# A change to a kernel

A Trainium2 kernel in raw Bass. Each change is traced through the code before it is run; then its result is given, and at the end why.

## The inputs

The reference program's inputs, by name, type and shape:

~~~text
L0_attn_hidden_states: float32 [8, 256, 256]
L0_attn_Wi: float32 [256, 256]
L0_attn_Wf: float32 [256, 256]
L0_attn_Wg: float32 [256, 256]
L0_attn_g_norm_weight: float32 [256]
L0_attn_Wo: float32 [256, 256]
L0_ffn_gate_w: float32 [8, 256]
L0_ffn_router_bias: float32 [8]
L0_ffn_W1: float32 [8, 256, 176]
L0_ffn_W3: float32 [8, 256, 176]
L0_ffn_W2: float32 [8, 176, 256]
L0_ffn_sw1: float32 [352, 256]
L0_ffn_sw3: float32 [352, 256]
L0_ffn_sw2: float32 [256, 352]
L1_attn_Wq: float32 [256, 256]
L1_attn_bq: float32 [256]
L1_attn_Wk: float32 [256, 256]
L1_attn_bk: float32 [256]
L1_attn_Wv: float32 [256, 256]
L1_attn_bv: float32 [256]
L1_attn_Wo: float32 [256, 256]
L1_attn_bo: float32 [256]
L1_ffn_gate_w: float32 [256, 16]
L1_ffn_expert_bias: float32 [16]
L1_ffn_shared_gate_w: float32 [256, 128]
L1_ffn_shared_up_w: float32 [256, 128]
L1_ffn_shared_down_w: float32 [128, 256]
L1_ffn_experts_gate_up: float32 [16, 256, 256]
L1_ffn_experts_down: float32 [16, 128, 256]
~~~

## The kernel

This version passes the check below. Parts that the changes do not touch are left out, as marked.

~~~python
import numpy as np
import concourse.bass as bass
from concourse import mybir
from contextlib import ExitStack
F32 = mybir.dt.float32
F16 = mybir.dt.float16
I32 = mybir.dt.int32
ALU = mybir.AluOpType
ACT = mybir.ActivationFunctionType
AX = mybir.AxisListType
P = 128
HALF = P // 2
D = 256
KD = D // P
# ... lines 15 to 19 left out
B, S = 8, 256
BT = S // P
T = B * S
NTT = T // P
GT = 4
NG = NTT // GT
GW = GT * P
# ... lines 27 to 29 left out
SCORE_SCALE = 0.5
# ... lines 31 to 50 left out
Q = 32
def macaron_kernel(nc, a, out):
    ctx = ExitStack()
    with ctx:
# ... lines 55 to 59 left out
        XT = sb("XT", [P, KD, T])
        XN = sb("XN", [P, NTT, ROW])
        Y2 = sb("Y2", [P, NTT, D])
        ident = sb("ident", [P, P])
        ones = sb("ones", [P, P])
# ... lines 65 to 75 left out
        epsc = sb("epsc", [P, 1])
# ... lines 77 to 80 left out
        for n, m in (("f0", MOE0), ("f1", MOE1)):
            w2 = w2_at[:, :].rearrange("p (k e d) -> p k e d", k=len(m.KH), e=m.E)
            LAYERS[n] = dict(
                m=m,
                router=sb(n + "_router", [P, KD, Q]),
                bias=sb(n + "_bias", [P, m.E]),
                w13=w13_at[:, 0:KD * m.E * 2 * m.H].rearrange("p (k e h) -> p k e h", k=KD, e=m.E),
                w2=[w2[0:kp, k] for k, kp in enumerate(m.KH)],
# ... lines 89 to 92 left out
        hw = {n: sb("h_" + n, [P, KD, D]) for n in ("wf", "wi", "wg", "wo")}
        hnorm = sb("h_norm", [P, KD])
# ... lines 95 to 99 left out
        st = sb("st", [P, NTT, 6])
        mv = sb("mv", [P, NTT, 2])
        sd = sb("sd", [P, NTT])
        rs = sb("rs", [P, NTT])
        shift = sb("shift", [P, NTT])
        wts = sb("wts", [P, 2, NTT])
        slots = sb("slots", [P, 2, NTT], I32)
# ... lines 107 to 129 left out
        f_score = c(NTT * MAXE)
        f_sel = c(GT * MAXE)
        f_tmp = c(GT * MAXE)
        f_all = c(NTT * MAXE)
        f_oh = [c(NTT * MAXE), c(NTT * MAXE)]
# ... lines 135 to 137 left out
        f_top = c(2, NTT)
        f_sum = c(NTT)
        f_slotf = c(2, NTT)
# ... lines 141 to 172 left out
        f_sg = [c(GW) for _ in range(2)]
        HTS = 9
        f_HT = c(HTS, GW)
        c = Carve()
        g_keep = [c(GW) for _ in range(KD)]
        g_in = [c(GW) for _ in range(KD)]
        g_si = [c(GW) for _ in range(KD)]
        g_t1 = [c(GW) for _ in range(KD)]
        g_o = [c(GW) for _ in range(KD)]
# ... lines 182 to 187 stand in the diff
        c = Carve()
        c.at = tiles_at
        qT = c(2, KD, S)
        kT = c(2, KD, S)
        vv = c(2, BT, D)
        pm = [c(2, S) for _ in range(2)]
        pT = [c(2, S) for _ in range(2)]
        fT = c(2, KD, S)
        mx = [c(2) for _ in range(2)]
# ... lines 197 to 199 left out
        bank = [ctx.enter_context(nc.psum_tensor(f"bank{i}", [P, 512], F32)) for i in range(8)]
        x_rows = nc.dram_tensor("slot_rows", (MAXE * SPACE, ROW), F32, kind="Internal").ap()
        y_slots = nc.dram_tensor("result_slots", (MOE1.TILES * P, D), F32, kind="Internal").ap()
        y_rows = {n: nc.dram_tensor(n + "_result_rows", (2 * T + L["m"].TILES * P, D), F32, kind="Internal").ap()
# ... lines 204 to 206 left out
        order = [("const", [(ident, a["ident"]), (ones, a["ones"]), (ones16, a["ones16"]),
                            (before16, a["before16"]), (iota, a["iota"]),
                            (tokens16, a["tokens16"]), (spare, a["spare"])])]
        for n in ("f0", "h", "f1", "a"):
            if n in LAYERS:
                L = LAYERS[n]
                order.append((n + "_router", [(L["router"][:, :, 0:L["m"].E], a[n + "_router"]), (L["bias"], a[n + "_bias"])]))
                order.append((n + "_shared", [(L["s1"], a[n + "_s1"]), (L["s3"], a[n + "_s3"]), (L["s2"], a[n + "_s2"])]))
                k0 = 0
                w2 = []
                for k, kp in enumerate(L["m"].KH):
                    w2.append((L["w2"][k], a[n + "_w2"][k0:k0 + kp]))
                    k0 += kp
                order.append((n + "_experts", [(L["w13"], a[n + "_w13"])] + w2))
            elif n == "h":
                order.append(("h", [(hw[k], a["h_" + k]) for k in hw] + [(hnorm, a["h_norm"])]))
            else:
                order.append(("a", [(aw[k], a["a_" + k]) for k in aw]
                              + [(abq, a["a_bq"]), (abk, a["a_bk"]), (abv, a["a_bv"]), (abo, a["a_bo"])]))
        for name, parts in order:
            loads[name] = (sem("in_" + name), 16 * len(parts))
        def load_now(eng, name):
            for dst, src in dict(order)[name]:
                full = dst[tuple(slice(None) for _ in dst.shape)]
# ... lines 231 to 252 left out
        UNITS = [(0, 2), (2, 4), (4, 6), (6, 8), (8, 12), (12, 16)]
        def stage(number, kind, prev):
            nd = BY_DVE[kind]
            copies = 2 * NG
            totals = dict(stats=NTT, aggr=NG, stdev=NG, rstd=NG, xn_dve=NG * nd, xn_act=NG * (GT - nd),
                          xT_psum=copies, xT=copies)
            mixes = kind in LAYERS
            if kind == "a":
                totals |= {k: len(UNITS) for k in ("aggr", "stdev", "rstd")}
            if kind != "h":
                totals["shift"] = totals["rstd"]
            lists = {}
            if mixes:
                m = LAYERS[kind]["m"]
                nk, tiles = len(m.KS), m.TILES
                totals |= dict(combined1=NTT, slotted=NG, rows_out=16 * 2 * NTT, rl_psum=NG, rl_copied=NG, lg_psum=NG, scored=NG,
                               route=ROUTE_STEPS + 3 * (tiles // 4), both=NG, carried=NG, pos_psum=NG, listed=1, list_psum=1, experts=1, starts=1,
                               up=NG * nk, silu=NG * nk, hid=NG * nk, down=NTT, shared_added=NTT)
                if prev is None:
                    totals |= dict(ends=1, filled=16 * m.E)
                totals |= dict(dest=tiles // 4)
                totals |= {k: tiles for k in ("r_xT_psum", "r_xT", "r_up", "r_silu", "r_hid", "r_hT_psum",
                                              "r_hT", "r_down", "r_y")}
                lists = dict(row_in=[16 * rows_due(m, tiles - 1, q) for q in range(R)], y_out=[16 * turns(tiles, q) for q in range(R)],
# ... lines 277 to 284 stand in the diff
                totals |= {k: B * HEADS for k in ("mx", "nm", "ri", "pT_psum")}
                totals |= dict(pT0=B * KD, pT1=B * KD)
            got = {k: count(k, n) for k, n in totals.items()}
            got |= {k: [count(f"{k}{q}", n) for q, n in enumerate(each)] for k, each in lists.items()}
            got |= dict(kind=kind, prev=prev, mixes=mixes, nd=nd, x_new=count(f"x_new{number % 2}", NTT))
            return got
        stages, prev = [], None
        kinds = ["f0", "h", "f0", "f1", "a", "f1"]
        for number, kind in enumerate(kinds):
            prev = stage(number, kind, prev)
            stages.append(prev)
# ... lines 296 to 298 left out
        def early(s):
            return s["prev"] is not None and s["prev"]["kind"] == "a"
# ... lines 301 to 307 left out
            return (h // 4, h % 4) if h >= 0 else (-1, 0)
        out_stored = sem("out_stored")
        def normalised(eng, s, g, t):
            nd = s["nd"]
            if t < nd:
                eng.wait_ge(*s["xn_dve"](nd * g + t + 1))
            else:
                eng.wait_ge(*s["xn_act"]((GT - nd) * g + t - nd + 1))
        HELD = {"f0": 2, "f1": NG}
# ... lines 317 to 323 stand in the diff
            return not known(j) or j >= n
        def sequences(body):
            for b in range(B):
                body(b, b % 2)
        def before(b, c):
            return (b, c - 1) if c else (b - 1, KD - 1)
        block = ctx.enter_context(nc.Block())
        @block.sync
        def _(sp):
# ... lines 333 to 348 left out
            for n, s in enumerate(stages):
# ... lines 350 to 353 left out
                if s["prev"] is None:
# ... lines 355 to 362 left out
                def starts(which, first, n, at):
                    _, got = nc.values_load_multi_w_load_instructions(
                        f_start[0:1, which, first:first + n], engines=(mybir.EngineType.SP,), min_val=0,
                        max_val=E * SPACE - P,
                        skip_runtime_bounds_check_because="the vector engine has limited them to the regions")
                    for k in range(n):
                        rows[which][first + k] = got[k]
                def load_rows(j):
# ... lines 371 to 374 left out
                    if j == 0:
                        if s["prev"] is None:
                            sp.wait_ge(*s["filled"](16 * E))
                        sp.wait_ge(*s["rows_out"](16 * 2 * NTT))
# ... lines 379 to 395 left out
                first = y_rows[s["kind"]][0:T, :].rearrange("(u t p) d -> u p t d", t=2, p=P)
                second = y_rows[s["kind"]][T:2 * T, :].rearrange("(u t p) d -> u p t d", t=2, p=P)
                for u in range(2 * NG):
                    sp.dma_start(XN[:, 2 * u:2 * u + 2, 0:D], first[u]).then_inc(s["y_in"][u].sem, 16)
                    sp.dma_start(Y2[:, 2 * u:2 * u + 2, :], second[u]).then_inc(s["y_in"][u].sem, 16)
                if s["prev"] is None:
# ... lines 402 to 414 left out
        def _(pool):
            for n in LAYERS:
                pool.memset(LAYERS[n]["router"][:, :, :], 0.0).then_inc(routers_set, 1)
            pool.memset(epsc[:, :], EPS).then_inc(eps_set, 1)
# ... lines 419 to 422 left out
            def in_turn(s, g, t):
                if early(s) and g == 0:
                    pool.wait_ge(*s["prev"]["s_psum"](12 + t))
# ... lines 426 to 437 left out
            for n, s in enumerate(stages):
# ... lines 439 to 457 left out
                if follows and follows["kind"] == "a":
                    for b in range(B):
                        span = slice(BT * b, BT * (b + 1))
# ... lines 461 to 465 left out
        def _(act):
            act.wait_ge(eps_set, 1)
            act.activation(unused[:, :], epsc[:, :], ACT.Sqrt)
            def stdev(s, g):
                act.wait_ge(*s["aggr"](g + 1))
                act.activation(sd[:, bass.ds(g * GT, GT)], mv[:, bass.ds(g * GT, GT), 1], ACT.Sqrt,
                               bias=epsc[:, :]).then_inc(s["stdev"].sem, 1)
            def normalise(s, g):
                act.wait_ge(*s["shift"](g + 1))
                for i in range(GT * g + s["nd"], GT * (g + 1)):
                    act.activation(XN[:, i, 0:D], X[:, i, :], ACT.Identity, scale=rs[:, i:i + 1],
                                   bias=shift[:, i:i + 1]).then_inc(s["xn_act"].sem, 1)
            def unit_stdev(s, n):
                first, end = UNITS[n]
                act.wait_ge(*s["aggr"](n + 1))
                act.activation(sd[:, first:end], mv[:, first:end, 1], ACT.Sqrt, bias=epsc[:, :]).then_inc(s["stdev"].sem, 1)
            def unit_normalise(s, n):
                act.wait_ge(*s["shift"](n + 1))
                for i in range(*UNITS[n]):
                    act.activation(XN[:, i, 0:D], X[:, i, :], ACT.Identity, scale=rs[:, i:i + 1],
                                   bias=shift[:, i:i + 1]).then_inc(s["xn_act"].sem, 1)
            def copy_pair(s, g, h, b):
                act.wait_ge(*s["xT_psum"](2 * g + h + 1))
                at = (GT * g + 2 * h) * P
                act.activation(XT[:, :, at:at + 2 * P], bank[b][:, :].rearrange("p (k n) -> p k n", k=KD),
                               ACT.Copy).then_inc(s["xT"].sem, 1)
            def copy_pairs(s, g, banks):
                copy_pair(s, g, 0, banks[0])
                copy_pair(s, g, 1, banks[1])
            def logits(s, g):
                act.wait_ge(*s["rl_psum"](g + 1))
                act.activation(lgT, logits_bank(s, g)[:, 0:P], ACT.Copy).then_inc(s["rl_copied"].sem, 1)
            def score(s, g):
                E = LAYERS[s["kind"]]["m"].E
                act.wait_ge(*s["lg_psum"](g + 1))
                act.activation(f_score[:, g * GT * E:(g + 1) * GT * E].rearrange("p (t e) -> p t e", e=E),
                               scores_bank(s, g)[:, 0:P].rearrange("p (t q) -> p t q", q=Q)[:, :, 0:E],
                               ACT.Sigmoid).then_inc(s["scored"].sem, 1)
            def mixture(s):
# ... lines 505 to 507 left out
                def shared_silu(n):
# ... lines 509 to 512 left out
                    act.activation(f_sg[n % 2][0:kp, :], bank[2 + n % 2][0:kp, :], ACT.Silu).then_inc(s["silu"].sem, 1)
                if not early(s):
                    stdev(s, 0)
                    normalise(s, 0)
                for g in range(EARLY if early(s) else 0, NG):
# ... lines 518 to 522 left out
                    if g == 0 and nk > 1:
                        stdev(s, g + 1)
# ... lines 525 to 527 left out
                    if g + 1 < NG and not (g == 0 and nk > 1):
                        stdev(s, g + 1)
# ... lines 530 to 538 left out
                def xT(j):
# ... lines 540 to 543 left out
                    act.activation(xsT[q % 2], bank[q % 2][:, 0:D].rearrange("p (k n) -> p k n", k=KD),
                                   ACT.Copy).then_inc(s["r_xT"].sem, 1)
                def silu(j):
# ... lines 547 to 550 left out
                    act.activation(sg[q % 2][:, 0:m.H], bank[2 + q % 2][:, 0:m.H], ACT.Silu).then_inc(s["r_silu"].sem, 1)
                def y(j):
# ... lines 553 to 556 left out
                    act.activation(ys[q], bank[6 + q % 2][:, 0:D], ACT.Copy).then_inc(s["r_y"].sem, 1)
                def full_tile(j):
                    silu(j)
                    xT(j + 2)
                    if j >= 2:
                        y(j - 2)
                def split_pair(a):
# ... lines 564 to 567 left out
                    if b + 2 < m.TILES:
                        xT(a + 2)
                        xT(b + 2)
                    y(a - 1)
                xT(0)
                xT(1)
                for j in range(m.FULL):
                    full_tile(j)
                for a in range(m.FULL, m.TILES, 2):
                    split_pair(a)
                y(m.TILES - 2)
                y(m.TILES - 1)
# ... lines 580 to 631 stand in the diff
                    act.wait_ge(*s["q_psum"](b + 1))
                    for c in range(KD):
                        act.activation(qT[:, side, c, :], bank[1][:, c * S:(c + 1) * S], ACT.Identity,
                                       bias=abq[:, c:c + 1]).then_inc(s["q"].sem, 1)
                def keys(b, side):
                    act.wait_ge(*s["k_psum"](b + 1))
                    for c in range(KD):
                        act.activation(kT[:, side, c, :], bank[1][:, c * S:(c + 1) * S], ACT.Identity,
                                       bias=abk[:, c:c + 1]).then_inc(s["k"].sem, 1)
                def exps(b, c):
                    for h in range(2):
# ... lines 643 to 646 left out
                        for q in range(BT):
                            act.activation(pm[h][:, q, :], bank[2 + h][:, q * S:(q + 1) * S], ACT.Exp,
                                           scale=SCORE_SCALE, bias=nm[h][:, q:q + 1],
                                           accum_out=sm[h][:, q:q + 1]).then_inc(s["exp"].sem, 1)
                def copy_pT(b, c):
                    act.wait_ge(*s["pT_psum"](HEADS * b + 2 * c + 1))
                    if after(b, 1) or c:
                        act.wait_ge(*s["f_psum"](KD * b + c))
                    act.activation(pT[0], bank[4][:, :].rearrange("p (k n) -> p k n", k=2),
                                   ACT.Copy).then_inc(s["pT0"].sem, 1)
                def features(b, c, side):
                    act.wait_ge(*s["f_psum"](KD * b + c + 1))
                    act.activation(fT[:, side, c, :], bank[6][:, c * S:(c + 1) * S], ACT.Copy).then_inc(s["fT"].sem, 1)
                def step(b, side):
                    for c in range(KD):
# ... lines 662 to 670 left out
                        if b in TRANSPOSED_AT:
                            copy_pair(s, TRANSPOSED_AT[b], c, 0)
# ... lines 673 to 676 left out
                        if at == 2 and 0 <= g <= EARLY:
                            copy_pair(follows, g, 0, 0)
# ... lines 679 to 682 left out
                        if at == 0 and 0 <= g <= EARLY:
                            stdev(follows, g)
                        if at == 1 and 0 <= g <= EARLY:
                            normalise(follows, g)
                        if at == 2 and 0 <= g <= EARLY:
                            copy_pair(follows, g, 1, 1)
# ... lines 689 to 692 left out
                copy_pair(s, 0, 0, 0)
# ... lines 694 to 698 left out
                copy_pair(s, 0, 1, 6)
# ... lines 700 to 712 left out
        def _(pe):
            loaded(pe, "const")
            def keep_busy(n, b):
                for _ in range(n):
                    pe.transpose(bank[b][:, 0:P], ident[:, :], ident[:, :])
            def transpose_pair(s, g, h, b):
                for t in (2 * h, 2 * h + 1):
                    normalised(pe, s, g, t)
                    for k in range(KD):
                        at = k * 2 * P + t % 2 * P
                        last = pe.transpose(bank[b][:, at:at + P], XN[:, GT * g + t, k * P:(k + 1) * P], ident[:, :])
                last.then_inc(s["xT_psum"].sem, 1)
            def transpose_pairs(s, g, banks):
                for h in range(2):
                    if g:
                        pe.wait_ge(*s["xT"](2 * (g - 1) + h + 1))
                    transpose_pair(s, g, h, banks[h])
            def logits(s, g):
                L = LAYERS[s["kind"]]
                pe.wait_ge(*s["xT"](2 * (g + 1)))
                for k in range(KD):
                    for t in range(GT):
                        last = pe.matmul(logits_bank(s, g)[t * Q:(t + 1) * Q, 0:P], L["router"][:, k, :],
                                         XT[:, k, (GT * g + t) * P:(GT * g + t + 1) * P],
# ... lines 737 to 741 left out
            def logits_back(s, g):
                pe.wait_ge(*s["rl_copied"](g + 1))
                if early(s) and g == EARLY:
                    pe.wait_ge(*s["prev"]["x_new"](NTT))
                if g:
                    placed(s, g)
                pe.transpose(scores_bank(s, g)[:, 0:P], lgT, ident[:, :]).then_inc(s["lg_psum"].sem, 1)
# ... lines 749 to 760 left out
            def mixture(s):
# ... lines 762 to 774 left out
                def shared_down(g):
                    pe.wait_ge(*s["hid"](nk * (g + 1)))
                    for h in range(2):
                        if g >= HELD[s["kind"]] + 2:
                            pe.wait_ge(*s["shared_added"](GT * (g - 2) + 2 * (h + 1)))
                        elif 0 < g < HELD[s["kind"]]:
                            pe.wait_ge(*s["shared_added"](GT * (g - 1) + 2 * (h + 1)))
# ... lines 782 to 793 left out
                for g in range(EARLY if early(s) else 0, NG):
# ... lines 795 to 803 left out
                    if g == 0:
# ... lines 805 to 807 left out
                        if s["prev"] is not None and s["prev"]["mixes"]:
                            pe.wait_ge(*s["prev"]["shared_added"](NTT))
# ... lines 810 to 836 left out
                def xT(j):
# ... lines 838 to 841 left out
                    for k in range(KD):
                        last = pe.transpose(bank[q % 2][:, k * P:(k + 1) * P], xs[:, q, k * P:(k + 1) * P], ident[:, :])
                    last.then_inc(s["r_xT_psum"].sem, 1)
                chosen = [{}, {}]
                def experts(which, first, n, at):
                    _, got = nc.values_load_multi_w_load_instructions(
                        f_eid[0:1, which, first:first + n], engines=(mybir.EngineType.PE,), min_val=0, max_val=E - 1,
                        skip_runtime_bounds_check_because="the vector engine has limited them to the experts")
                    for k in range(n):
                        chosen[which][first + k] = got[k]
                def whose(j):
                    if j < m.FULL:
                        return [(slice(0, P), bass.ds(chosen[0][j], 1))]
                    e = j - m.FULL
                    return [(slice(0, HALF), bass.ds(chosen[1][e], 1)), (slice(HALF, P), slice(e, e + 1))]
# ... lines 857 to 866 left out
                def hid(j):
# ... lines 868 to 871 left out
                    for k, kp in enumerate(m.KH):
                        last = pe.transpose(bank[4 + q % 2][0:kp, k * P:(k + 1) * P],
                                            hh[q % 2][:, k * kp:(k + 1) * kp], ident[:, :])
                    last.then_inc(s["r_hT_psum"].sem, 1)
                def down(j):
# ... lines 877 to 880 left out
                    for k, kp in enumerate(m.KH):
# ... lines 882 to 885 left out
                def full_tile(j):
# ... lines 887 to 890 left out
                    xT(j + 2)
# ... lines 892 to 895 left out
                def split_pair(a):
# ... lines 897 to 904 left out
                    if b + 2 < m.TILES:
                        xT(a + 2)
                        xT(b + 2)
# ... lines 908 to 914 left out
                xT(0)
                xT(1)
                for j in range(m.FULL):
                    full_tile(j)
                for a in range(m.FULL, m.TILES, 2):
                    split_pair(a)
                down(m.TILES - 2)
                down(m.TILES - 1)
                pe.wait_ge(*s["r_y"](m.TILES))
                for n in range(HELD_UP[nk], NG * nk):
                    shared_up(n)
                for g in range(HELD[s["kind"]], NG):
# ... lines 927 to 958 stand in the diff
                        i = GT * g + t
                        if i >= 2:
                            pe.wait_ge(*s["x_new"](i - 1))
                        for c in range(KD):
                            last = pe.matmul(bank[6 + t % 2][:, 0:D], g_t[:, g % 2, c, t * P:(t + 1) * P], hw["wo"][:, c, :],
                                             start=(c == 0), stop=(c == KD - 1))
# ... lines 965 to 977 stand in the diff
                follows = s["next"]
                loaded(pe, "a")
                def project(b, w, psum):
                    for c in range(KD):
                        for k in range(KD):
                            last = pe.matmul(bank[1][:, c * S:(c + 1) * S], aw[w][:, k, c * P:(c + 1) * P],
                                             XT[:, k, b * S:(b + 1) * S], start=(k == 0), stop=(k == KD - 1))
                    last.then_inc(psum.sem, 1)
                def queries(b):
                    pe.wait_ge(*s["xT"](b + 1))
# ... lines 988 to 990 left out
                def keys(b):
                    pe.wait_ge(*s["q"](KD * (b + 1)))
                    g, at = ripe(b - 1, 1)
                    if at == 3 and 0 <= g < EARLY:
                        pe.wait_ge(*follows["xT"](2 * (g + 1)))
                    project(b, "wk", s["k_psum"])
                def values(b, side):
                    pe.wait_ge(*s["xT"](b + 1))
# ... lines 999 to 1002 left out
                    for t in range(BT):
                        for k in range(KD):
                            last = pe.matmul(bank[7][:, t * D:(t + 1) * D], XT[:, k, (BT * b + t) * P:(BT * b + t + 1) * P],
                                             aw["wv"][:, k, :], start=(k == 0), stop=(k == KD - 1))
                    last.then_inc(s["v_psum"].sem, 1)
                def scores(b, c, side):
                    if c == 0:
                        pe.wait_ge(*s["k"](KD * (b + 1)))
                    if b == 0 and c == 0:
                        pe.wait_ge(*s["prev"]["shared_added"](NTT))
                    if after(b, 1) or c:
                        pe.wait_ge(*s["exp"](BT * (HEADS * b + 2 * c)))
                    for q in range(BT):
                        for h in range(2):
                            r = slice(h * HD, (h + 1) * HD)
# ... lines 1018 to 1020 left out
                def transpose_weights(b, c):
                    for h in range(2):
# ... lines 1023 to 1026 left out
                        for k in range(BT):
                            for q in range(BT):
                                last = pe.transpose(bank[4 + h][:, k * S + q * P:k * S + (q + 1) * P],
                                                    pm[h][:, q, k * P:(k + 1) * P], ident[:, :])
                        last.then_inc(s["pT_psum"].sem, 1)
                def features(b, c, side):
# ... lines 1033 to 1043 left out
                    last.then_inc(s["f_psum"].sem, 1)
                def project_out(b, side):
                    pe.wait_ge(*s["fT"](KD * (b + 1)))
                    if not known(b) or b + 2 < B:
                        pe.wait_ge(*s["v"](b + 3))
                    else:
                        pe.wait_ge(*s["x_new"](BT * b))
                    for t in range(BT):
                        for c in range(KD):
                            last = pe.matmul(bank[7][:, t * D:(t + 1) * D], fT[:, side, c, t * P:(t + 1) * P],
                                             aw["wo"][:, c, :], start=(c == 0), stop=(c == KD - 1))
                    last.then_inc(s["o_psum"].sem, 1)
                def step(b, side):
                    for c in range(KD):
# ... lines 1058 to 1067 left out
                        if b in TRANSPOSED_AT:
                            pe.wait_ge(*s["xT"](2 * TRANSPOSED_AT[b] + c))
# ... lines 1070 to 1075 left out
                        if c == 1 and b:
                            project_out(b - 1, 1 - side)
                        if at == 1 and 0 < g <= EARLY:
                            positions(follows, g - 1)
                        if at == 2 and 0 <= g <= EARLY:
                            if g:
                                placed(follows, g)
                            else:
                                pe.wait_ge(*s["xT"](2 * NG))
# ... lines 1085 to 1110 left out
        def _(dve):
            def constants():
# ... lines 1113 to 1115 left out
                dve.tensor_scalar(region[:, :], iota[:, 0:MAXE], float(SPACE), None, ALU.mult).then_inc(numbers_set, 1)
# ... lines 1117 to 1128 left out
            def shared_add(s, g):
                for h in range(2):
                    dve.wait_ge(*s["down"](GT * g + 2 * (h + 1)))
                    for t in (2 * h, 2 * h + 1):
                        i = GT * g + t
                        dve.scalar_tensor_tensor(X[:, i, :], down_bank(s, g, h)[:, t % 2 * D:(t % 2 + 1) * D], 0.5, X[:, i, :],
                                                 ALU.mult, ALU.add).then_inc(s["shared_added"].sem, 1)
            def combine(s, g):
# ... lines 1137 to 1140 left out
                dve.wait_ge(*s["shared_added"](GT * (g + 1)))
                for u in (2 * g, 2 * g + 1):
                    combine_pair(s, u)
            def combine_pair(s, u):
                dve.wait_ge(*s["y_in"][u](32))
                for i in (2 * u, 2 * u + 1):
                    dve.scalar_tensor_tensor(X[:, i, :], XN[:, i, 0:D], wts[:, 0, i:i + 1], X[:, i, :],
                                             ALU.mult, ALU.add).then_inc(s["combined1"].sem, 1)
                for i in (2 * u, 2 * u + 1):
                    dve.wait_ge(*s["combined1"](i + 1))
                    dve.scalar_tensor_tensor(X[:, i, :], Y2[:, i, :], wts[:, 1, i:i + 1], X[:, i, :],
                                             ALU.mult, ALU.add).then_inc(s["x_new"].sem, 1)
            def taken(s, g):
                if s["prev"] is None:
                    dve.wait_ge(x_in[g], 16)
                else:
                    if s["prev"]["mixes"]:
                        combine(s["prev"], g)
                    dve.wait_ge(*s["prev"]["x_new"](GT * (g + 1)))
# ... lines 1160 to 1170 left out
            def unit(s, n):
                first, end = UNITS[n]
# ... lines 1173 to 1176 left out
            def unit_scales(s, n):
                span = slice(*UNITS[n])
                dve.wait_ge(*s["stdev"](n + 1))
                dve.reciprocal(rs[:, span], sd[:, span]).then_inc(s["rstd"].sem, 1)
                dve.wait_ge(*s["rstd"](n + 1))
                dve.scalar_tensor_tensor(shift[:, span], mv[:, span, 0], -1.0, rs[:, span],
                                         ALU.mult, ALU.mult).then_inc(s["shift"].sem, 1)
            def scales(s, g):
                span = slice(GT * g, GT * (g + 1))
                dve.wait_ge(*s["stdev"](g + 1))
                dve.reciprocal(rs[:, span], sd[:, span]).then_inc(s["rstd"].sem, 1)
                dve.wait_ge(*s["rstd"](g + 1))
                dve.scalar_tensor_tensor(shift[:, span], mv[:, span, 0], -1.0, rs[:, span],
                                         ALU.mult, ALU.mult).then_inc(s["shift"].sem, 1)
            def normalise(s, g):
                for i in range(GT * g, GT * g + s["nd"]):
                    dve.tensor_scalar(XN[:, i, 0:D], X[:, i, :], mv[:, i, 0:1], rs[:, i:i + 1],
                                      ALU.subtract, ALU.mult).then_inc(s["xn_dve"].sem, 1)
            def scale_all(s, g):
                span = slice(GT * g, GT * (g + 1))
                dve.wait_ge(*s["stdev"](g + 1))
                dve.reciprocal(rs[:, span], sd[:, span]).then_inc(s["rstd"].sem, 1)
                dve.wait_ge(*s["rstd"](g + 1))
                normalise(s, g)
            def routing(s):
# ... lines 1202 to 1220 left out
                def choose(g, first=True, second=True):
                    span = slice(GT * g, GT * (g + 1))
# ... lines 1223 to 1245 left out
                                          by_expert(f_oh[1], g), ALU.add).then_inc(s["both"].sem, 1)
                def place(g):
                    span = slice(GT * g, GT * (g + 1))
# ... lines 1249 to 1254 left out
                    dve.tensor_copy(slots[:, :, span], f_slotf[:, :, span]).then_inc(s["slotted"].sem, 1)
# ... lines 1256 to 1258 left out
                def tile_lists():
                    if s["prev"] is None:
                        dve.tensor_copy(f_end[:, 0:E], carry(NG)).then_inc(s["ends"].sem, 1)
                    full, half = f_tilf[:, 0, 0:E], f_tilf[:, 1, 0:E]
# ... lines 1263 to 1285 left out
                    dve.tensor_tensor(f_diag, ident[:, 0:HALF].unsqueeze(1).broadcast_to((P, 3, HALF)),
                                      f_list[:, :].unsqueeze(2).broadcast_to((P, 3, HALF)), ALU.mult).then_inc(s["listed"].sem, 1)
# ... lines 1288 to 1332 left out
                def shared_hidden(first, end):
                    for n in range(first, end):
# ... lines 1335 to 1339 left out
                        dve.tensor_tensor(f_HT[0:kp, n % HTS, :], f_sg[n % 2][0:kp, :], bank[4 + n % 2][0:kp, :],
                                          ALU.mult).then_inc(s["hid"].sem, 1)
# ... lines 1342 to 1344 left out
            def mixture(s):
# ... lines 1346 to 1357 left out
                if not early(s):
                    arrive(0)
                    if s["prev"] is None:
# ... lines 1361 to 1409 left out
                def hid(j):
# ... lines 1411 to 1414 left out
                    dve.tensor_tensor(hh[q % 2][:, 0:m.H], sg[q % 2][:, 0:m.H], bank[2 + q % 2][:, m.H:2 * m.H],
                                      ALU.mult).then_inc(s["r_hid"].sem, 1)
                def hidT(j):
# ... lines 1418 to 1421 left out
                    for k, kp in enumerate(m.KH):
# ... lines 1423 to 1443 left out
                    split_pair(a)
                weights()
                shared_hidden(HELD_UP[nk], NG * nk)
                if s["next"] is None or s["next"]["kind"] != "h":
                    for g in range(HELD[s["kind"]], NG - 1):
                        shared_add(s, g)
                assert steps[0] == ROUTE_STEPS + 3 * (NT // 4), steps
            def recurrence(s):
                def front(g):
# ... lines 1453 to 1462 stand in the diff
                                                          ALU.mult, ALU.add)
                        last.then_inc(s["scan"].sem, 1)
                def back(g):
# ... lines 1466 to 1482 stand in the diff
                        dve.scalar_tensor_tensor(X[:, i, :], bank[6 + i % 2][:, 0:D], g_rms[:, i:i + 1], X[:, i, :],
                                                 ALU.mult, ALU.add).then_inc(s["x_new"].sem, 1)
                for g in range(2):
                    taken(s, g)
                    moments(s, g)
                    scale_all(s, g)
                for g in range(NG):
                    front(g)
# ... lines 1491 to 1505 stand in the diff
                r = ahead["routing"] = routing(follows)
                def values(b, side):
                    dve.wait_ge(*s["v_psum"](b + 1))
                    if after(b, 2):
                        dve.wait_ge(*s["f_psum"](KD * (b - 1)))
                    dve.tensor_tensor(vv[:, side], bank[7][:, :].rearrange("p (t d) -> p t d", t=BT),
                                      abv[:, :].unsqueeze(1).broadcast_to((P, BT, D)), ALU.add).then_inc(s["v"].sem, 1)
                def maxima(b, c):
                    dve.wait_ge(*s["s_psum"](KD * b + c + 1))
                    for h in range(2):
# ... lines 1516 to 1519 left out
                        dve.tensor_scalar(nm[h], mx[h], -SCORE_SCALE, None, ALU.mult).then_inc(s["nm"].sem, 1)
                def copy_pT(b, c):
                    dve.wait_ge(*s["pT_psum"](HEADS * b + 2 * c + 2))
                    if after(b, 1) or c:
                        dve.wait_ge(*s["f_psum"](KD * b + c))
                    dve.tensor_copy(pT[1], bank[5][:, :].rearrange("p (k n) -> p k n", k=2)).then_inc(s["pT1"].sem, 1)
                def weights(b, c):
                    for h in range(2):
# ... lines 1528 to 1531 left out
                        for q in range(BT):
                            dve.tensor_scalar(pm[h][:, q, :], pm[h][:, q, :], ri[h][:, q:q + 1], None,
                                              ALU.mult).then_inc(s["pm"].sem, 1)
                def add_out(b):
                    dve.wait_ge(*s["o_psum"](b + 1))
                    dve.wait_ge(*s["bo"](b + 1))
                    for t in range(BT):
                        x = X[:, BT * b + t, :]
                        dve.tensor_tensor(x, bank[7][:, t * D:(t + 1) * D], x, ALU.add).then_inc(s["x_new"].sem, 1)
                def step(b, side):
                    for c in range(KD):
                        if b < B:
                            maxima(b, c)
                        if c == 0 and b >= 2:
                            add_out(b - 2)
# ... lines 1547 to 1559 left out
                        if at == 0 and 0 < g <= EARLY:
                            r["choose"](g - 1, second=False)
# ... lines 1562 to 1567 left out
                        if c == 0 and b in (1, 2):
                            dve.wait_ge(*s["prev"]["x_new"](GT * (b + 2)))
# ... lines 1570 to 1574 left out
                        if 2 * b + c < NG:
                            combine_pair(s["prev"], NG + 2 * b + c)
                        if at == 1 and 0 < g <= EARLY:
                            r["place"](g - 1)
                        if at == 0 and 0 < g <= EARLY:
                            r["choose"](g - 1, first=False)
                    if b == B:
                        add_out(b - 1)
                def arrive(n):
                    first, end = UNITS[n]
                    dve.wait_ge(*s["prev"]["shared_added"](GT * (first // GT + 1)))
                    combine_pair(s["prev"], n)
                    dve.wait_ge(*s["prev"]["x_new"](end))
                    statistics(s, first, end)
# ... lines 1589 to 1597 left out
                dve.wait_ge(*s["prev"]["shared_added"](NTT))
# ... lines 1599 to 1610 left out
def constants():
    k = np.arange(P)
    return {
        "ident": np.eye(P, dtype=np.float32),
# ... lines 1615 to 1665 left out
~~~

## The check

Each version is built for the chip and then run in the instruction-level simulator with its race detector on. The run must end, and the outputs must be finite and agree with the reference within bounds. A version can fail by a data race, a semaphore race, a deadlock, NaN or inf, wrong values, a read of memory that it has not written, or a refusal by the build. The simulator fills memory that was never written with NaN and refuses most reads of bytes that still belong to an earlier tile. The race detector takes semaphore waits and drains, with what follows from them, as order. Queue order serves between TensorE's matmuls and transposes, except in the row-tile case below; on another engine it does not order a compute instruction's write after an earlier compute instruction's read, whatever the distance. It also counts as data races, when nothing orders them, two engines on one PSUM bank and 32-partition quadrant, reads included; two matmuls from different row tiles of one tiling mode into one bank and quadrant; and two Pool instructions in which different Q7 cores both read or both write the same 16 partitions, the cores being counted from each operand's start partition. A wait on an engine's compute instruction covers its earlier compute instructions. Most reads of SBUF or PSUM bytes last written under another tensor's name are refused, padding included.

## Change 1, to the kernel above

~~~diff
--- before.py
+++ after.py
@@ -182,6 +182,7 @@
         g_so = [c(GW) for _ in range(KD)]
         g_sq = c(2, KD, GW)
         g_gw = [c(GW) for _ in range(KD)]
+        g_rows = c(P)
         g_ms = c(NTT)
         g_rms = c(NTT)
         g_t = c(2, KD, GW)
@@ -277,8 +278,8 @@
                              y_in=[32] * (2 * NG))
             elif kind == "h":
                 totals |= {k: KD * NG for k in ("f_psum", "i_psum", "g_psum", "keep", "in_", "si", "sq", "t1",
-                                                "t2", "scan", "gw", "so", "t3", "t")}
-                totals |= dict(ms_psum=NG, ms=NG // 2, rms=NG // 2, o_psum=NTT)
+                                                "scan", "gw", "so", "t")}
+                totals |= dict(ms_psum=NG, ms_rows=NG, ms_back=NG, ms=NG, rms=NG, o_psum=NTT)
             else:
                 totals |= dict(q_psum=B, q=B * KD, k_psum=B, k=B * KD, v_psum=B, v=B, s_psum=B * KD,
                                f_psum=B * KD, fT=B * KD, o_psum=B, bo=B, exp=B * 2 * HEADS, pm=B * 2 * HEADS)
@@ -317,7 +318,9 @@
         HELD_UP = {len(MOE0.KS): 11, len(MOE1.KS): NG}
         def down_bank(s, g, half):
             held = g - HELD[s["kind"]]
-            return bank[(6, 7)[half] if held < 0 or held % 2 == 0 else (2, 4)[half]]
+            return bank[(6, 7)[half] if held < 0 or held % 2 == 0 else (4, 5)[half]]
+        def gate_bank(g, k, c):
+            return bank[2 + (3 * KD * g + KD * k + c) % 4]
         def known(j):
             return isinstance(j, int)
         def after(j, n):
@@ -580,52 +583,67 @@
                 for n in range(HELD_UP[nk], NG * nk):
                     shared_silu(n)
             def recurrence(s):
-                def first(g):
+                def forget(g):
                     for c in range(KD):
                         n = KD * g + c
-                        f, i, gate = (bank[2 + (3 * n + k) % 4][:, :] for k in range(3))
                         act.wait_ge(*s["f_psum"](n + 1))
                         if g:
                             act.wait_ge(*s["scan"](n - KD + 1))
-                        act.activation(g_keep[c], f, ACT.Sigmoid).then_inc(s["keep"].sem, 1)
-                        act.activation(g_in[c], f, ACT.Sigmoid, scale=-1.0).then_inc(s["in_"].sem, 1)
-                        if c and g + 1 < NG:
-                            copy_pair(s, g + 1, 0, 0)
-                        act.wait_ge(*s["i_psum"](n + 1))
-                        act.activation(g_si[c], i, ACT.Sigmoid).then_inc(s["si"].sem, 1)
-                        if c and g + 1 < NG:
-                            copy_pair(s, g + 1, 1, 0)
-                        act.wait_ge(*s["g_psum"](n + 1))
-                        if g >= 2:
-                            act.wait_ge(*s["ms_psum"](g - 1))
-                        act.activation(g_sq[:, g % 2, c, :], gate, ACT.Square).then_inc(s["sq"].sem, 1)
-                        if g:
-                            act.wait_ge(*s["t"](n - KD + 1))
-                        act.activation(g_gw[c], gate, ACT.Copy, scale=hnorm[:, c:c + 1]).then_inc(s["gw"].sem, 1)
-                def mean_squares(half):
-                    act.wait_ge(*s["ms_psum"](2 * half + 2))
-                    act.activation(g_ms[:, 2 * GT * half:2 * GT * (half + 1)], bank[1][:, 2 * GT * half:2 * GT * (half + 1)],
-                                   ACT.Sqrt, scale=1.0 / D, bias=epsc[:, :]).then_inc(s["ms"].sem, 1)
-                def second(g):
+                        act.activation(g_keep[c], gate_bank(g, 0, c)[:, :], ACT.Sigmoid).then_inc(s["keep"].sem, 1)
+                        act.activation(g_in[c], gate_bank(g, 0, c)[:, :], ACT.Sigmoid, scale=-1.0).then_inc(s["in_"].sem, 1)
+                def squares(g):
+                    act.wait_ge(*s["ms_psum"](g + 1))
+                    if g:
+                        act.wait_ge(*s["ms_back"](g))
+                    act.activation(g_rows, bank[1][:, 0:P], ACT.Copy).then_inc(s["ms_rows"].sem, 1)
+                def inputs(g):
+                    for c in range(KD):
+                        act.wait_ge(*s["i_psum"](KD * g + c + 1))
+                        act.activation(g_si[c], gate_bank(g, 1, c)[:, :], ACT.Silu).then_inc(s["si"].sem, 1)
+                def gate(g, c):
+                    n = KD * g + c
+                    act.wait_ge(*s["g_psum"](n + 1))
+                    if g >= 2:
+                        act.wait_ge(*s["ms_psum"](g - 1))
+                    act.activation(g_sq[:, g % 2, c, :], gate_bank(g, 2, c)[:, :], ACT.Square).then_inc(s["sq"].sem, 1)
+                    if g:
+                        act.wait_ge(*s["t"](n - KD + 1))
+                    act.activation(g_gw[c], gate_bank(g, 2, c)[:, :], ACT.Copy, scale=hnorm[:, c:c + 1]).then_inc(s["gw"].sem, 1)
+                def output(g):
                     for c in range(KD):
                         n = KD * g + c
                         act.wait_ge(*s["scan"](n + 1))
                         if g:
                             act.wait_ge(*s["t"](n - KD + 1))
-                        act.activation(g_so[c], g_o[c], ACT.Sigmoid).then_inc(s["so"].sem, 1)
+                        act.activation(g_so[c], g_o[c], ACT.Silu).then_inc(s["so"].sem, 1)
+                def mean_squares(g):
+                    act.wait_ge(*s["ms_back"](g + 1))
+                    act.activation(g_ms[:, GT * g:GT * (g + 1)], bank[1][:, P:2 * P].rearrange("p (t q) -> p t q", q=Q)[:, :, 0],
+                                   ACT.Sqrt, scale=1.0 / D, bias=epsc[:, :]).then_inc(s["ms"].sem, 1)
                 act.activation(unused[:, :], epsc[:, :], ACT.Sqrt)
                 loaded(act, "h")
                 stdev(s, 0)
                 copy_pairs(s, 0, (0, 1))
-                stdev(s, 1)
                 for g in range(NG):
-                    first(g)
+                    forget(g)
+                    if g == 0:
+                        stdev(s, 1)
+                    else:
+                        squares(g - 1)
+                    inputs(g)
+                    if g + 1 < NG:
+                        copy_pair(s, g + 1, 0, 0)
+                    gate(g, 0)
+                    if g + 1 < NG:
+                        copy_pair(s, g + 1, 1, 0)
+                    gate(g, 1)
+                    output(g)
                     if g + 2 < NG:
                         stdev(s, g + 2)
-                    if g == 2:
-                        mean_squares(0)
-                    second(g)
-                mean_squares(1)
+                    if g:
+                        mean_squares(g - 1)
+                squares(NG - 1)
+                mean_squares(NG - 1)
             def attention(s):
                 follows = s["next"]
                 def queries(b, side):
@@ -927,32 +945,50 @@
                     shared_down(g)
             def recurrence(s):
                 loaded(pe, "h")
+                released = [s["in_"], s["in_"], s["si"], s["si"], s["gw"], s["gw"]]
+                def product(g, k, c):
+                    w, psum = (("wf", s["f_psum"]), ("wi", s["i_psum"]), ("wg", s["g_psum"]))[k]
+                    m = 3 * KD * g + KD * k + c
+                    if m >= 4:
+                        before_g, order = divmod(m - 4, 3 * KD)
+                        pe.wait_ge(*released[order](KD * before_g + order % KD + 1))
+                    for kk in range(KD):
+                        last = pe.matmul(gate_bank(g, k, c)[:, :], hw[w][:, kk, c * P:(c + 1) * P],
+                                         XT[:, kk, g * GW:(g + 1) * GW], start=(kk == 0), stop=(kk == KD - 1))
+                    last.then_inc(psum.sem, 1)
+                def next_pair(g, h):
+                    pe.wait_ge(*s["xT"](2 * g + h))
+                    transpose_pair(s, g, h, 0)
                 def project(g):
                     pe.wait_ge(*s["xT"](2 * (g + 1)))
+                    product(g, 0, 0)
+                    product(g, 0, 1)
+                    if g:
+                        squares(g - 1)
+                    else:
+                        pe.wait_ge(*s["prev"]["shared_added"](NTT))
+                    product(g, 1, 0)
+                    product(g, 1, 1)
+                    if g:
+                        squares_back(g - 1)
+                    if g + 1 < NG:
+                        next_pair(g + 1, 0)
+                    product(g, 2, 0)
+                    if g + 1 < NG:
+                        next_pair(g + 1, 1)
+                    product(g, 2, 1)
+                def squares(g):
+                    pe.wait_ge(*s["sq"](KD * (g + 1)))
+                    if g:
+                        pe.wait_ge(*s["ms"](g))
                     for c in range(KD):
-                        n = KD * g + c
-                        for k, (w, psum) in enumerate((("wf", s["f_psum"]), ("wi", s["i_psum"]), ("wg", s["g_psum"]))):
-                            m = 3 * n + k
-                            if m >= 4:
-                                pe.wait_ge(*(s["in_"], s["t1"], s["gw"])[(m - 4) % 3]((m - 4) // 3 + 1))
-                            for kk in range(KD):
-                                last = pe.matmul(bank[2 + m % 4][:, :], hw[w][:, kk, c * P:(c + 1) * P],
-                                                 XT[:, kk, g * GW:(g + 1) * GW], start=(kk == 0), stop=(kk == KD - 1))
-                            last.then_inc(psum.sem, 1)
-                            if g + 1 < NG and c and k < 2:
-                                pe.wait_ge(*s["xT"](2 * (g + 1) + k))
-                                transpose_pair(s, g + 1, k, 0)
-                        if c == 0 and g:
-                            squares(g - 1)
-                def squares(g):
-                    if g == 2:
-                        pe.wait_ge(*s["ms"](1))
-                    pe.wait_ge(*s["sq"](KD * (g + 1)))
-                    for t in range(GT):
-                        for c in range(KD):
-                            last = pe.matmul(bank[1][:, GT * g + t:GT * g + t + 1], g_sq[:, g % 2, c, t * P:(t + 1) * P], ones[:, 0:1],
+                        for t in range(GT):
+                            last = pe.matmul(bank[1][t * Q:(t + 1) * Q, 0:P], ones[:, 0:Q], g_sq[:, g % 2, c, t * P:(t + 1) * P],
                                              start=(c == 0), stop=(c == KD - 1))
                     last.then_inc(s["ms_psum"].sem, 1)
+                def squares_back(g):
+                    pe.wait_ge(*s["ms_rows"](g + 1))
+                    pe.transpose(bank[1][:, P:2 * P], g_rows, ident[:, :]).then_inc(s["ms_back"].sem, 1)
                 def project_out(g):
                     pe.wait_ge(*s["t"](KD * (g + 1)))
                     for t in range(GT):
@@ -965,13 +1001,13 @@
                         last.then_inc(s["o_psum"].sem, 1)
                 transpose_pair(s, 0, 0, 0)
                 transpose_pair(s, 0, 1, 1)
-                pe.wait_ge(*s["prev"]["shared_added"](NTT))
                 for g in range(NG):
                     project(g)
                     if g >= 2:
                         project_out(g - 2)
+                project_out(NG - 2)
                 squares(NG - 1)
-                project_out(NG - 2)
+                squares_back(NG - 1)
                 project_out(NG - 1)
                 keep_busy(24, 0)
             def attention(s):
@@ -1453,10 +1489,8 @@
                     for c in range(KD):
                         n = KD * g + c
                         dve.wait_ge(*s["si"](n + 1))
-                        dve.tensor_tensor(g_t1[c], g_si[c], bank[2 + (3 * n + 1) % 4][:, :], ALU.mult).then_inc(s["t1"].sem, 1)
+                        dve.tensor_tensor(g_t1[c], g_si[c], g_in[c], ALU.mult).then_inc(s["t1"].sem, 1)
                         dve.wait_ge(*s["t1"](n + 1))
-                        dve.tensor_tensor(g_t1[c], g_t1[c], g_in[c], ALU.mult).then_inc(s["t2"].sem, 1)
-                        dve.wait_ge(*s["t2"](n + 1))
                         for b in range(GW // S):
                             seq = slice(b * S, (b + 1) * S)
                             last = dve.tensor_tensor_scan(g_o[c][:, seq], g_keep[c][:, seq], g_t1[c][:, seq], 0.0,
@@ -1466,17 +1500,15 @@
                     for c in range(KD):
                         n = KD * g + c
                         dve.wait_ge(*s["so"](n + 1))
-                        dve.tensor_tensor(g_so[c], g_o[c], g_so[c], ALU.mult).then_inc(s["t3"].sem, 1)
-                        dve.wait_ge(*s["t3"](n + 1))
                         dve.wait_ge(*s["gw"](n + 1))
                         if g >= 2:
                             dve.wait_ge(*s["o_psum"](GT * (g - 1)))
                         dve.tensor_tensor(g_t[:, g % 2, c, :], g_so[c], g_gw[c], ALU.mult).then_inc(s["t"].sem, 1)
-                def output_scales(half):
-                    span = slice(2 * GT * half, 2 * GT * (half + 1))
-                    dve.wait_ge(*s["ms"](half + 1))
+                def output_scales(g):
+                    span = slice(GT * g, GT * (g + 1))
+                    dve.wait_ge(*s["ms"](g + 1))
                     dve.reciprocal(g_rms[:, span], g_ms[:, span]).then_inc(s["rms"].sem, 1)
-                    dve.wait_ge(*s["rms"](half + 1))
+                    dve.wait_ge(*s["rms"](g + 1))
                 def add_out(s, g):
                     for i in range(GT * g, GT * (g + 1)):
                         dve.wait_ge(*s["o_psum"](i + 1))
@@ -1491,15 +1523,15 @@
                     if g + 2 < NG:
                         taken(s, g + 2)
                         moments(s, g + 2)
-                        scale_all(s, g + 2)
-                    if g == 2:
-                        output_scales(0)
                     if g >= 2:
+                        output_scales(g - 2)
                         add_out(s, g - 2)
                     back(g)
-                output_scales(1)
-                add_out(s, NG - 2)
-                add_out(s, NG - 1)
+                    if g + 2 < NG:
+                        scale_all(s, g + 2)
+                for g in (NG - 2, NG - 1):
+                    output_scales(g)
+                    add_out(s, g)
             def attention(s):
                 loaded(dve, "a")
                 follows = s["next"]
~~~

### Trace

1. Inventory by hunk.
- Carve: `g_rows = c(P)` is added, so `g_ms`, `g_rms`, `g_t` move up 512 bytes.
- Totals: `t2`, `t3` go; `ms_rows`, `ms_back` come; `ms` and `rms` become NG.
- `down_bank`: odd held groups go from banks (2,4) to (4,5). `gate_bank` is new, over banks 2 to 5.
- ACT recurrence: reordered; Silu replaces Sigmoid; row copy of bank 1; square root per group.
- PE recurrence: gates ordered f,f,i,i,g,g; `released`; squares as 32-row matmuls plus a transpose; the `shared_added(NTT)` wait moves.
- DVE: two multiplies go; scales per group; `scale_all` comes after `back`.

2. Space. Names in the carve from `g_keep` to `g_t` total 6·1024+2048+1024+128+16+16+2048 = 11424 words. The growth is 512 bytes and the capacity is left out, so no comparison with it is made. Semaphore names balance, two for two.

3. Gate banks. Index m = 6g+2k+c, bank 2+m%4. For g=0: f in 2,3; i in 4,5; g in 2,3. For g=1: f in 4,5; i in 2,3; g in 4,5. Does each reuse wait for the right reader? m=4 gives order 0, `in_`(1); m=6 gives order 2, si(1); m=8 gives gw(1); m=10 gives divmod(6,6)=(1,0), in_(3). For g=3, m=23: 19 gives (3,1), in_(8). Each is the last ACT reader of its bank: `in_` follows `keep`, `gw` follows `sq`. DVE no longer reads these banks, since `t1` takes `g_in[c]` from SBUF.

4. The moved `shared_added` wait. Products (0,0,0) and (0,0,1) write banks 2 and 3 before it. Held results of f0 lie in 6,7 (g=2) and 4,5 (g=3), so 2 and 3 hold none. Earlier readers of 2,3 are the routed tiles' `silu` and `hid`, which PE's `r_y(m.TILES)` wait covers, and the `shared_silu` instructions; `shared_down` waits `hid(nk*(g+1))`, all of them for g=3, and each hid consumed its silu. Products i, in 4 and 5, follow the wait. Bank 4,5 writes by `shared_down(3)` come after all hid reads too.

5. ACT now writes `g_keep[0]` over the f_ carve before `shared_added(NTT)`. PE reads of `f_HT` precede f_psum(1) on PE; DVE's hid writes and earlier `weights()` are covered by the hid wait. `shared_add` touches X and PSUM, not the carve. DMA users of the tiles are ordered through y_in, the normalised XN and xT(2), as far as printed.

6. Can `shared_add` deadlock the PE? Work before DVE `front(0)` is unchanged, and the old wait stood earlier than the new one. ACT `stdev(s,1)` now follows `forget(0)`, which needs f_psum(2); those products need only group 0's XT. DVE `scale_all(1)` waits stdev(2), so it proceeds.

7. Loop g=0. PE: i products, next_pair(1,0) on xT(2), g product (in_(1)), next_pair(1,1) on xT(3). ACT: inputs, copy to XT giving xT(3), gate(0,0), copy giving xT(4), gate(0,1), output on scan from `front(0)`, stdev(2) on aggr(3). DVE: front(0), moments(2), back(0), scale_all(2) on stdev(3). Every wait is met by something earlier.

8. Loop g=1. PE squares(0) on sq(2), then squares_back(0) on ms_rows(1), which ACT gives after forget(1) with f_psum(4) already issued. next_pair(2,0) needs DVE scale_all(2), done in trip 0. ACT mean_squares(0) needs ms_back(1). DVE moments(3) precedes back(1), so ACT stdev(3) is met; scale_all(3) closes the trip.

9. Loop g=2,3 and tail. PE squares(1) waits ms(1), from the end of ACT trip 1. next_pair(3,·) uses scale_all(3) of DVE trip 1. project_out(0) needs x_new(1) upward; DVE after front(2) does output_scales(0) with ms(1) and add_out(0). back(2) then waits o_psum(4). Trip 3 repeats with ms(2) and o_psum(8). In the tail, project_out(2) needs x_new(10), so add_out(2), so ms(3), which ACT gives after output(3), using ms_back(3) from project(3). squares(3) and squares_back(3) then feed ms(4). No cycle.

10. Bank 1. The squares output is `bank[1][t * Q:(t + 1) * Q, 0:P]`: M=32, K=128, starts 0,32,64,96, one full row tile. With c outer and t inner, four groups are open, each in its own quadrant; the Trainium skill's PSUM page says groups in different quadrants of one bank are independent, since `first_mm` clears only quadrants written. ACT copies columns 0 to 127 before the transpose, which waits ms_rows, writes 128 to 255. ACT reads those after ms_back, and the next squares waits `ms`(g). No two engines meet there. First use follows xT(2), so the pair-1 transpose has been read.

11. Values. Row 32t+q of `g_rows` holds the channel sum for token p of tile t; transposed it is column 32t+q; q=0 gives [P,4] matching `g_ms[:, GT*g:GT*(g+1)]`. Silu(i)·sigmoid(-f) and Silu(o)·gw equal the former products.

12. SBUF reuse. `g_in`, `g_si`, `g_t1`: forget(g) waits scan of both c of g-1, and si follows. `g_o`: the scan of g follows back(g-1), which waited so. `g_so`, `g_gw` wait t. `g_sq` waits ms_psum(g-1). `g_rows` waits ms_back(g). `g_t` waits o_psum(GT*(g-1)). DVE's read of `g_in` is covered by the later `si` of ACT.

13. f0 followed by f1 (stages 2, 3). Held bank 5 is new there, and DVE does the last `shared_add` in the next stage. PE waits `shared_added(NTT)` in its g==0 branch; which banks are written before that, and where `logits_bank` points, is left out. Banks 2, 4, 6, 7 were protected before; bank 5 needs the same. The skill does not say; the printed lines show no write of bank 5 ahead of the wait.

14. Weighing. No printed line yields a fault. The riskiest new accesses are products f of trip 0 ahead of `shared_added`, closed by `down_bank` now giving (4, 5), and the bank 1 sharing, closed by `pe.wait_ge(*s["ms"](g))`. The remaining doubt is bank 5 at the f0 to f1 boundary, which would be a race. The forecast is a pass.

Verdict before the run: it passes the check (chance of passing: 79 in 100).

### Result

The version passed the check. It also gave the right result on a Trainium2 chip.

## Why change 1 passed

A near version failed with a data race:

~~~text
PsumBankConflict: PSUM bank conflict (core 0): Activation READ(bank1) and the earlier PE WRITE(bank1) both use PSUM bank 1, partitions 0-31, and nothing orders them: the earlier instruction is PE instruction #571 and engine Activation is only synchronized with PE instructions through #562.
Prior Instruction I-6637 :  PE Matmult out=[dt.float32@bank1_set:[[512, 32], [1, 128]]] in=[dt.float32@arena_set+7680:[[14400, 128], [1, 128]], dt.float32@ones_set:[[128, 128], [1, 32]]] start_tensor_calc=False stop_tensor_calc=True tile_size=(128, 32) tile_position=(0, 0) 
[cut]
~~~

From that version to this one:

~~~diff
--- before.py
+++ after.py
@@ -322,6 +322,4 @@
         def gate_bank(g, k, c):
             return bank[2 + (3 * KD * g + KD * k + c) % 4]
-        def means(g):
-            return bank[1][:, P * (1 + g % 2):P * (2 + g % 2)]
         def known(j):
             return isinstance(j, int)
@@ -621,5 +619,5 @@
                 def mean_squares(g):
                     act.wait_ge(*s["ms_back"](g + 1))
-                    act.activation(g_ms[:, GT * g:GT * (g + 1)], means(g).rearrange("p (t q) -> p t q", q=Q)[:, :, 0],
+                    act.activation(g_ms[:, GT * g:GT * (g + 1)], bank[1][:, P:2 * P].rearrange("p (t q) -> p t q", q=Q)[:, :, 0],
                                    ACT.Sqrt, scale=1.0 / D, bias=epsc[:, :]).then_inc(s["ms"].sem, 1)
                 act.activation(unused[:, :], epsc[:, :], ACT.Sqrt)
@@ -640,6 +638,4 @@
                         copy_pair(s, g + 1, 1, 0)
                     gate(g, 1)
-                    if g == NG - 1:
-                        squares(g)
                     output(g)
                     if g + 2 < NG:
@@ -647,4 +643,5 @@
                     if g:
                         mean_squares(g - 1)
+                squares(NG - 1)
                 mean_squares(NG - 1)
             def attention(s):
@@ -984,5 +981,5 @@
                     pe.wait_ge(*s["sq"](KD * (g + 1)))
                     if g:
-                        pe.wait_ge(*s["ms_rows"](g))
+                        pe.wait_ge(*s["ms"](g))
                     for c in range(KD):
                         for t in range(GT):
@@ -992,7 +989,5 @@
                 def squares_back(g):
                     pe.wait_ge(*s["ms_rows"](g + 1))
-                    if g >= 2:
-                        pe.wait_ge(*s["ms"](g - 1))
-                    pe.transpose(means(g), g_rows, ident[:, :]).then_inc(s["ms_back"].sem, 1)
+                    pe.transpose(bank[1][:, P:2 * P], g_rows, ident[:, :]).then_inc(s["ms_back"].sem, 1)
                 def project_out(g):
                     pe.wait_ge(*s["t"](KD * (g + 1)))
@@ -1009,10 +1004,9 @@
                 for g in range(NG):
                     project(g)
-                    if g == NG - 1:
-                        squares(g)
                     if g >= 2:
                         project_out(g - 2)
+                project_out(NG - 2)
+                squares(NG - 1)
                 squares_back(NG - 1)
-                project_out(NG - 2)
                 project_out(NG - 1)
                 keep_busy(24, 0)
~~~

The easiest place to break was PSUM bank 1. PE writes the row sums there and the transpose back, while ACT reads both. `mean_squares(g)` reads bank 1 after `ms_back`, so the next group's matmuls must not start before that read ends. `pe.wait_ge(*s["ms"](g))` in PE `squares` ensures this.

The near version waited there for `ms_rows`, which covers the row copy but not the `mean_squares` that ACT issues after it. Its `means(g)` alternated column ranges, and the `ms(g - 1)` wait stood in `squares_back`, after the matmuls. Different columns do not help: the check and the PSUM page both decide by bank and quadrant. The message shows an ACT read of bank 1 against a PE matmul with `ones_set` as stationary operand. ACT was synchronized only through #562, while the write is #571. Offset 7680 is `g_sq` side 1, c = 1, so an odd group. The reader is likely `mean_squares` of the preceding group.

The tail had to move too. ACT formerly ran `squares(NG - 1)` before `mean_squares(NG - 2)`. Under the new wait, PE `squares(3)` would need `ms(3)` while ACT waited for `ms_psum(4)`: a cycle (not run). Now ACT finishes `mean_squares(2)` first, and PE issues `project_out(NG - 2)` before `squares(NG - 1)`.

The trace in hindsight. Step 10 decided it: it traced bank 1 through row copy, transpose and read, and closed it with the `ms` wait; step 9 closed the tail without a cycle. Steps 5 and 13 rested in part on left-out lines: DMA users of the reused area, and bank 5 at the f0 to f1 boundary, where `logits_bank` is not printed. Step 2 could not compare its total with the capacity. The passing check settles these for the simulator and build; the separate chip run gave right values, which does not by itself prove the ordering there.

To carry over. When a change makes PE and ACT take turns in one PSUM bank, check that each PE write waits for the last ACT read of that bank and quadrant, even at other columns, and that the stronger wait leaves no cycle in the last trip.
